# A change to a kernel

A Trainium2 kernel in raw Bass. Each change is traced through the code before it is run; then its result is given, and at the end why.

## The inputs

From the reference program:

~~~python
kernel_name = 'mk_xattn_seq_d4_seqx_r8_4c3444'
~~~

The reference program's inputs, by name, type and shape:

~~~text
x: float32 [8, 128, 256]
ctx_2048: float32 [8, 128, 256]
mask_BxS2_ik0: int32 [8, 128]
mask_BxS2_bf1: bool [8, 128]
mask_Bx1x2048_bf1: bool [8, 1, 256]
L0_xattn_Wqkv0: float32 [3072, 128]
L0_xattn_Wqkv1: float32 [3072, 128]
L0_xattn_Winj0: float32 [3072, 128]
L0_xattn_Winj1: float32 [3072, 128]
L0_xattn_Wo: float32 [128, 1024]
L0_xattn_bo: float32 [128]
L0_xattn_r_w_bias: float32 [16, 64]
L1_xattn_q_w: float32 [256, 256]
L1_xattn_q_b: float32 [256]
L1_xattn_kv_w: float32 [256, 512]
L1_xattn_kv_b: float32 [512]
L1_xattn_out_w: float32 [256, 256]
L1_xattn_out_b: float32 [256]
L1_xattn_postnorm_w: float32 [256]
L1_xattn_mlp_w1: float32 [256, 1024]
L1_xattn_mlp_b1: float32 [1024]
L1_xattn_mlp_w2: float32 [1024, 256]
L1_xattn_mlp_b2: float32 [256]
L2_xattn_ln1_w: float32 [256]
L2_xattn_ln1_b: float32 [256]
L2_xattn_q_w: float32 [256, 256]
L2_xattn_q_b: float32 [256]
L2_xattn_k_w: float32 [256, 256]
L2_xattn_k_b: float32 [256]
L2_xattn_v_w: float32 [256, 256]
L2_xattn_v_b: float32 [256]
L2_xattn_cproj_w: float32 [256, 256]
L2_xattn_cproj_b: float32 [256]
L2_xattn_ln2_w: float32 [256]
L2_xattn_ln2_b: float32 [256]
L2_xattn_fc_w: float32 [256, 1024]
L2_xattn_fc_b: float32 [1024]
L2_xattn_proj_w: float32 [1024, 256]
L2_xattn_proj_b: float32 [256]
L3_xattn_Wq: float32 [128, 128]
L3_xattn_bq: float32 [128]
L3_xattn_Wk: float32 [128, 128]
L3_xattn_bk: float32 [128]
L3_xattn_Wv: float32 [128, 128]
L3_xattn_bv: float32 [128]
~~~

## The kernel

This version passes the check below. Parts that the changes do not touch are left out, as marked.

~~~python
from contextlib import ExitStack
import concourse.bass as bass
from concourse import mybir
from concourse.alu_op_type import AluOpType as ALU
F32 = mybir.dt.float32
BF16 = mybir.dt.bfloat16
I32 = mybir.dt.int32
U8 = mybir.dt.uint8
ACT = mybir.ActivationFunctionType
AX_X = mybir.AxisListType.X
P = 128
B = 8
D = 256
NH = 16
HG = 4
NG = NH // HG
# ... lines 17 to 19 left out
GELU_A = 0.044715
# ... lines 21 to 26 left out
for _name, _n in (("vb1", D), ("ob1", D), ("pw", D), ("b2", D), ("ln1w", D), ("ln1b", D), ("vb2", D),
                  ("cb", D), ("ln2w", D), ("ln2b", D), ("pb", D), ("bv", P)):
    ROWS[_name] = (sum(n for _, n in ROWS.values()), _n)
NROWS = sum(n for _, n in ROWS.values())
# ... lines 31 to 55 stand in the diff
    with ExitStack() as stack:
        def sb(name, shape, dt=F32):
            return stack.enter_context(nc.sbuf_tensor(name, shape, dt))
        def ps(name):
            return stack.enter_context(nc.psum_tensor(name, [P, 512], F32))
        def sem(name):
            return stack.enter_context(nc.semaphore(name))
        MX = [ps(f"MX{i}") for i in range(2)]
        SC = [ps(f"SC{i}") for i in range(2)]
        PV = [ps(f"PV{i}") for i in range(2)]
        GP = [ps(f"GP{i}") for i in range(2)]
        W0 = sb("W0", [P, 6, 4, 512])
        WO = sb("WO", [P, 8, P])
        W1QK = sb("W1QK", [P, 2, 2, D])
        W1V = sb("W1V", [P, 2, D])
        W1O = sb("W1O", [P, NG, D])
        W2QKV = sb("W2QKV", [P, 3, 2, D])
        W2O = sb("W2O", [P, NG, D])
        WA = sb("WA", [P, 2, 1024])
# ... lines 75 to 78 left out
        ident = sb("ident", [P, P])
        identb = sb("identb", [P, P], BF16)
        hmask = sb("hmask", [P, 8 + 16])
# ... lines 82 to 86 left out
        A0 = work[:, 0:8 * D].rearrange("p (c l) -> p c l", l=D)
        Q12 = work[:, 0:NH * P].rearrange("p (h l) -> p h l", l=P)
        Q3 = work[:].rearrange("p (h l) -> p h l", l=D)
        X, T, G = (work[:, 1024 * i:1024 * i + 1024] for i in range(3))
# ... lines 91 to 94 left out
        hT = sb("hT", [P, 2, D])
        Q0 = sb("Q0", [P, NH, D])
        K0 = sb("K0", [P, 8, D])
        K0b = sb("K0b", [P, 2, 2, D], BF16)
        Qb = sb("Qb", [P, 2, HG, D], BF16)
        V0 = sb("V0", [P, 2, 1024])
# ... lines 101 to 105 left out
        U3 = sb("U3", [P, NG, D])
        x0, lat, junk, rec = (U3[:, i, :] for i in range(4))
        K1 = sb("K1", [P, 2, D])
        K1b = sb("K1b", [P, 2, D], BF16)
        V1 = sb("V1", [P, 2, NH, 32])
        K2 = sb("K2", [P, 2, P])
        K2b = sb("K2b", [P, 2, P], BF16)
        V2 = sb("V2", [P, NH, 32])
        K3 = sb("K3", [P, D])
        K3b = sb("K3b", [P, D], BF16)
        V3 = V1
        den = rec[:, 0:P]
        Ax = sb("Ax", [P, NG, P])
# ... lines 119 to 121 left out
        xa = sb("xa", [P, D])
        xb = sb("xb", [P, D])
        oT = sb("oT", [P, 2, P])
        x1 = sb("x1", [P, D])
# ... lines 126 to 136 left out
        b2row = sb("b2row", [P, P], BF16)
        b3row = sb("b3row", [P, D], BF16)
# ... lines 139 to 144 left out
        scratch = nc.dram_tensor("scratch", [P, NG, D], F32, kind="Internal").ap()
        def col(name, i=0):
            return cols[:, COLS[name][0] + i:COLS[name][0] + i + 1]
        def colrange(name, a, b):
            return cols[:, COLS[name][0] + a:COLS[name][0] + b]
        def row(name):
            return rows[:, ROWS[name][0]:ROWS[name][0] + ROWS[name][1]]
        ld_w0 = [sem(f"ld_w0_{i}") for i in range(6)]
        ld_proj, ld_par, ld_rows, ld_wo, ld_w1, ld_w2, ld_w3, ld_mlp, ld_ctx, ld_res, ld_msk, ld_c3, st_u3, st_out = (
            sem(n) for n in ("ld_proj", "ld_par", "ld_rows", "ld_wo", "ld_w1", "ld_w2", "ld_w3", "ld_mlp", "ld_ctx",
                             "ld_res", "ld_msk", "ld_c3", "st_u3", "st_out"))
        const_p, const_v = sem("const_p"), sem("const_v")
        mx_full = [sem(f"mx_full{i}") for i in range(2)]
        gp_full = [sem(f"gp_full{i}") for i in range(2)]
# ... lines 159 to 168 stand in the diff
        (s_msk, s_xm, s_nst, s_ninv, s_xn, s_v, s_std, s_o3) = (
            sem("s_" + n) for n in ("msk", "xm", "nst", "ninv", "xn", "v", "std", "o3"))
        v_step, p_step, f_step, v_apart, p_apart = (
            sem(n) for n in ("v_step", "p_step", "f_step", "v_apart", "p_apart"))
# ... lines 173 to 176 left out
        class Order:
# ... lines 178 to 182 left out
            def bank_taken(self, name):
# ... lines 184 to 186 left out
                if n < 0:
                    name, k = (PROJ[n], 0) if is_first(self.b) else (BODY[n], self.b - 1)
                else:
                    name = self.names[n]
# ... lines 191 to 197 stand in the diff
            return Order(LAST if is_last(b) else BODY, b * (len(BODY) // 2) + len(PROJ) // 2, b)
        prologue = Order(PROJ, 0, None)
        def mx_bank_taken(b, n):
            L, g, u = MX_UNITS[n - 2]
            k = b - 1 if n < 2 else b
            if u == "T":
                return nmT_ready, 16 * k + 4 * L + g + 1
# ... lines 205 to 213 stand in the diff
            eng.wait_ge(s, value)
        class Apart:
            def __init__(self, eng, scratch, s, per_batch):
                self.eng, self.scratch, self.s, self.per_batch = eng, scratch, s, per_batch
            def begin(self, b):
                self.b, self.n = b, 0
            def wait(self, *waits):
                for s, v in waits:
                    wait(self.eng, s, v)
                wait(self.eng, self.s, self.b * self.per_batch + self.n)
                self.eng.tensor_tensor(self.scratch, half[:], half[:], ALU.add).then_inc(self.s, 1)
                self.n += 1
            def end(self):
                assert self.n == self.per_batch, self.n
        class Chain:
            def __init__(self, eng, s, per_batch):
                self.eng, self.s, self.per_batch = eng, s, per_batch
            def begin(self, b):
                self.b, self.n = b, 0
            def step(self, instruction, apart=None):
                instruction.then_inc(self.s, 1)
                self.n += 1
                if apart is not None:
                    apart.wait((self.s, self.b * self.per_batch + self.n))
                else:
                    self.eng.wait_ge(self.s, self.b * self.per_batch + self.n)
# ... lines 240 to 246 left out
        def order_of_maxima(L):
            steps = STEPS[L]
            before = [[] for _ in range(NG * steps + 1)]
            for _, g, u in (unit for unit in MX_UNITS if unit[0] == L):
                at = g * steps - 1 if u == "T" else g * steps + u - steps - 1
                before[max(at, -1)].append((g, u))
            return before
# ... lines 254 to 268 left out
        def _(sp):
# ... lines 270 to 292 left out
            def body(b):
                wait(sp, s_V3, b)
                sp.dma_start(hT[:, :, 0:P], ctxT_in[b]).then_inc(ld_ctx, 16)
                sp.dma_start(uC[:], ctx_in[b]).then_inc(ld_ctx, 16)
                wait(sp, s_x0, b)
                sp.dma_start(zR[:], z_in[b]).then_inc(ld_res, 16)
                wait(sp, s_msk, N_MSK * b)
                sp.dma_start(m1row[0:1, :], mask1[b]).then_inc(ld_msk, 16)
                sp.dma_start(m1col[:], mask1[b].rearrange("o p -> p o")).then_inc(ld_msk, 16)
                sp.dma_start(m2row[0:1, :], mask2[b]).then_inc(ld_msk, 16)
                sp.dma_start(m2col[:], mask2[b].rearrange("o p -> p o")).then_inc(ld_msk, 16)
                sp.dma_start(m3row[:], mask3[b].to_broadcast([P, D])).then_inc(ld_msk, 16)
                for c in range(2):
# ... lines 306 to 312 stand in the diff
                    store_batch(b - 1)
                sp.wait_ge(s_x1, b + 1)
                load_mlp(w2a, w2b)
                if not is_last(b):
                    sp.wait_ge(s_x3, b + 1)
                    load_mlp(w1a, w1b)
                sp.wait_ge(s_U3, 2 * b + 2)
                sp.dma_start(scratch, U3[:]).then_inc(st_u3, 16)
                sp.wait_ge(st_u3, 16 * b + 16)
                for q in range(3):
                    for g in range(NG):
                        src = scratch.rearrange("(s r) g i -> g s r i", r=32)[g][:, 8 * q:8 * q + 8, :]
                        sp.dma_start(C3[32 * g:32 * g + 32, q, :], src).then_inc(ld_c3, 16)
            every_batch(sp, body)
            store_batch(B - 1)
            sp.wait_ge(st_out, 16 * B)
        @block.tensor
        def _(pe):
# ... lines 331 to 337 stand in the diff
                if name[0] in "qk":
                    for c in range(2):
                        piece, at = divmod((2 * i + c + (8 if name[0] == "k" else 0)) * P, 512)
                        pe.wait_ge(ld_w0[piece], 16)
                        for s in range(2):
                            dst = GP[bank][:, c * D + s * P:c * D + s * P + P]
                            pe.matmul(dst, W0[:, piece, 2 * s, at:at + P], zP[:, s * P:s * P + P],
                                      start=True, stop=False)
                            mm = pe.matmul(dst, W0[:, piece, 2 * s + 1, at:at + P], uP[:, s * P:s * P + P],
                                           start=False, stop=True)
                else:
# ... lines 349 to 351 left out
                    mm = pe.matmul(GP[bank][:], uP[:, s * P:s * P + P], W0[:, 4 + w, 2 * s + 1, :],
                                   start=False, stop=True)
                mm.then_inc(gp_full[bank], 1)
            def maxima_pass(b, L, Kb, mrow, ready):
# ... lines 356 to 364 left out
                def maxima(g, u):
                    n = MX_UNITS.index((L, g, u))
                    dst = MX[n % 2]
                    wait(pe, *mx_bank_taken(b, n))
                    if mrow is not None:
                        keys = mrow.shape[1]
                        pe.matmul(dst[:].rearrange("p (a k) -> p a k", k=keys), sel[:, HG, :],
                                  mrow.unsqueeze(1).to_broadcast([P, 512 // keys, keys]), start=True, stop=False,
                                  skip_group_check=True)
                    if L in (0, 3):
                        parts = [(HG * g + u, s) for s in range(2)]
                    else:
                        per = HG // steps
                        parts = [(HG * g + per * u + j, 0) for j in range(per)]
                    w = 512 // len(parts)
                    for j, (h, s) in enumerate(parts):
                        mm = pe.matmul(dst[:, j * w:j * w + w], Qb[:, g % 2, h % HG, s * P:s * P + P], Kb(h),
                                       start=mrow is None, stop=True, skip_group_check=True)
                    mm.then_inc(mx_full[n % 2], 1)
                def shift_rows(g):
                    n = MX_UNITS.index((L, g, "T"))
                    rows_out = MX[n % 2][:].bitcast(BF16)
                    wait(pe, *mx_bank_taken(b, n))
                    pe.wait_ge(nm_ready, 16 * b + 4 * L + g + 1)
                    for s in range(halves):
                        mm = pe.transpose(rows_out[0:8, s * P:s * P + P], nm[:, g % 2, s, :], identb[:])
                    mm.then_inc(mx_full[n % 2], 1)
                def make(g, u):
                    if u == "T":
                        shift_rows(g)
                    else:
                        if u == 0:
# ... lines 397 to 403 stand in the diff
                    heads, kc, w = unit_heads(L, g, u)
                    wait(pe, p_ready, SC_N * b + n - 1)
                    if u == 0:
                        pe.wait_ge(nmT_ready, 16 * b + 4 * L + g + 1)
                    for j, h in enumerate(heads):
                        dst = SC[n % 2][:, j * w:j * w + w]
                        pe.matmul(dst, sel[:, h % HG, :], nmT[:, g % 2, 0:w], start=True, stop=False,
                                  skip_group_check=True)
                        mm = pe.matmul(dst, K(h)[:, kc * P:kc * P + P], Qf(h), start=False, stop=True,
                                       skip_group_check=True)
                    mm.then_inc(sc_full, 1)
                def pv(g, u):
                    n = SC_BASE[L] + g * steps + u
                    heads, kc, w = unit_heads(L, g, u)
# ... lines 418 to 422 left out
                    for j, h in enumerate(heads):
                        if L == 0:
                            dst, v = PV[m % 2][64 * j:64 * j + 64, 0:D], V[:, kc, h * 64:h * 64 + 64]
                        else:
                            s = 32 * (h % HG)
                            dst, v = PV[m % 2][s:s + 32, at:at + w], V(h, kc)
                        mm = pe.matmul(dst, v, Pr[:, n % 4, j * w:j * w + w], start=(kc == 0),
                                       stop=(kc == 1 or L == 2), skip_group_check=True)
                    mm.then_inc(pv_done, 1)
                def denominator(c):
                    pe.wait_ge(ps_ready, 8 * b + c + 1)
                    for j in range(2):
                        mm = pe.matmul(PV[c % 2][64 * j:64 * j + 64, D:2 * D], ones[:],
                                       Psum[:, c % 2, j * D:j * D + D], start=True, stop=True,
                                       skip_group_check=True)
                    mm.then_inc(den_done, 1)
                def out_chunk(c):
                    bank, n = o.at("wo")
                    if c == 0:
                        pe.wait_ge(*o.bank_taken("wo"))
                        pe.wait_ge(ld_wo, 16)
                    pe.wait_ge(s_A0, 8 * b + c + 1)
                    mm = pe.matmul(GP[bank][:, 0:D], WO[:, c, :], A0[:, c, :], start=(c == 0), stop=(c == 7),
                                   skip_group_check=True)
# ... lines 447 to 459 stand in the diff
                        beside(n)
                    if L == 0 and n % 2 and n >= 3:
# ... lines 462 to 472 left out
            def maxima0(b):
                return maxima_pass(b, 0, lambda h: K0b[:, h // HG % 2, h // 2 % 2, :], None, [])
            def body(b):
                o = order_of(b)
                def fill(*names):
                    if not is_last(b):
                        for name in names:
                            project(name, o, b + 1)
                def begin(name, *ready):
                    bank, n = o.at(name)
                    pe.wait_ge(*o.bank_taken(name))
                    for s, v in ready:
                        pe.wait_ge(s, v)
                    return GP[bank], gp_full[bank]
                def transpose_pair(name, src, ready):
                    g, full = begin(name, ready)
                    for c in range(2):
                        mm = pe.transpose(g[:, c * P:c * P + P], src[:, c * P:c * P + P], ident[:])
                    mm.then_inc(full, 1)
                def heads_T(name, W, rhs, width, *ready):
                    g, full = begin(name, *ready)
                    for m in range(2):
                        for c in range(2):
                            mm = pe.matmul(g[:, m * width:m * width + width], W[:, c, m * P:m * P + P], rhs(c),
                                           start=(c == 0), stop=(c == 1), skip_group_check=True)
                    mm.then_inc(full, 1)
                def slots_out(name, W, which):
                    g, full = begin(name)
                    for s in range(NG):
                        pe.wait_ge(s_Ax, 8 * b + 4 * which + s + 1)
                        mm = pe.matmul(g[:, 0:D], Ax[:, s, :], W[:, s, :], start=(s == 0), stop=(s == NG - 1))
                    mm.then_inc(full, 1)
                def mlp_in(name, *ready):
                    g, full = begin(name, *ready)
                    for j in range(4):
                        f = 4 * int(name[1]) + j
                        for c in range(2):
                            mm = pe.matmul(g[:, j * P:j * P + P], WA[:, c, f * P:f * P + P], oT[:, c, :],
                                           start=(c == 0), stop=(c == 1), skip_group_check=True)
                    mm.then_inc(full, 1)
                def mlp_out(name, which):
                    g, full = begin(name)
                    for f in range(8):
                        if f % 4 == 0:
# ... lines 517 to 588 stand in the diff
            for name in PROJ:
                project(name, prologue, 0)
            for unit in early_maxima(None):
                maxima0(0)(*unit)
            every_batch(pe, body)
        @block.scalar
        def _(act):
            def take(o, name):
                bank, n = o.at(name)
                act.wait_ge(gp_full[bank], n + 1)
                return GP[bank]
# ... lines 600 to 614 left out
            def cast(b, L, g):
                j = 4 * L + g - 2
                k, j = (b - 1, j + 16) if j < 0 else (b, j)
                wait(act, mx_done, SC_N * k + SC_BASE[j // 4] + (j % 4 + 1) * STEPS[j // 4])
                dst = Qb[:, g % 2]
                if L == 0:
                    act.wait_ge(s_K0, 4 * b + g + 1)
                    act.activation(K0b[:, g % 2], K0[:, 2 * g:2 * g + 2, :], ACT.Copy)
# ... lines 623 to 637 stand in the diff
                    n += SC_BASE[L]
                    act.wait_ge(sc_full, SC_N * b + n + 1)
                    wait(act, pv_done, SC_N * b + n - 3)
                    if 4 <= n < 20:
                        act.wait_ge(ps_ready, 8 * b + (n - 4) // 2 + 1)
                    bias = {0: 0.0, 1: bcol[:, kc:kc + 1], 2: bcol[:, 2:3], 3: bcol[:, 3 + kc:4 + kc]}[L]
                    act.activation(Pr[:, n % 4, :], SC[n % 2][:], ACT.Exp, bias=bias, scale=scale)\
# ... lines 645 to 652 stand in the diff
                for n in range(NG * steps):
                    for g, u in order_of_maxima(L)[n]:
                        if u == "T":
                            shift_rows(b, L, g)
                    exp(n)
                    if (n + lead) % steps == 0 and 2 <= (n + lead) // steps < NG:
                        cast(b, L, (n + lead) // steps)
                    if after:
                        after(n)
            def std3(b):
                act.wait_ge(s_v, b + 1)
                wait(act, st_out, 16 * b)
                act.activation(C3[:, 3, :], C3[:, 1, :], ACT.Sqrt).then_inc(s_std, 1)
            def mlp(b, which, between):
# ... lines 667 to 673 stand in the diff
                    act.wait_ge(s_T, 4 * b + 2 * which + i + 1)
                    act.activation(T[:, h], T[:, h], ACT.Tanh, scale=GELU_C).then_inc(s_th, 1)
            def body(b):
                o = order_of(b)
                def fill(*names):
                    if not is_last(b):
                        for name in names:
                            project(name, o)
# ... lines 682 to 719 stand in the diff
                    act.activation(U3[:, 2 * i:2 * i + 2, :].rearrange("p g i -> p (g i)"), PV[(PV_BASE[3] + i) % 2][:],
                                   ACT.Copy).then_inc(s_U3, 1)
                def after(n):
# ... lines 723 to 742 left out
        def _(dve):
# ... lines 744 to 746 left out
            def take(o, name):
                bank, n = o.at(name)
                dve.wait_ge(gp_full[bank], n + 1)
                return GP[bank]
# ... lines 751 to 759 left out
            def maxima(b, L, g, u):
# ... lines 761 to 766 left out
                if halves == 2:
                    dst, a = mx[:, g % 2, :, u], 2
                else:
                    a = HG // steps
                    dst = mx[:, g % 2, 0, a * u:a * u + a]
                dve.tensor_reduce(dst, MX[n % 2][:].rearrange("p (a k) -> p a k", a=a), AX_X, ALU.max,
                                  negate=True).then_inc(mx_done, 1)
                if u == steps - 1:
                    m, hi, lo = mx[:, g % 2, 0:halves], nm[:, g % 2, 0:halves, 0:4], nm[:, g % 2, 0:halves, 4:8]
                    dve.wait_ge(mx_done, SC_N * b + SC_BASE[L] + (g + 1) * steps)
# ... lines 777 to 786 stand in the diff
                    if after_step:
                        after_step(n)
            def quotient0(b, c):
                dve.wait_ge(den_done, 8 * b + c + 1)
                wait(dve, s_Ax, 8 * b) if c == 0 else dve.wait_ge(s_A0, 8 * b + c)
                chain.step(dve.reciprocal(rec, PV[c % 2][:, D:2 * D]))
                dve.tensor_tensor(A0[:, c, :], PV[c % 2][:, 0:D], rec, ALU.mult).then_inc(s_A0, 1)
            def quotient(b, L, g):
                bank = PV[(PV_BASE[L] + g) % 2][:, 0:P]
                used = NG * (L - 1) + g
                apart.wait((s_Ax, 8 * b + used) if used else (s_A0, 8 * b + 8),
                           (pv_done, SC_N * b + SC_BASE[L] + (g + 1) * STEPS[L]))
                chain.step(dve.stream_shuffle(den, bank, [16 + r % 16 for r in range(32)]))
                chain.step(dve.reciprocal(den, den))
# ... lines 801 to 810 stand in the diff
                at = HG * (i % 3)
                if i == 3:
                    dve.wait_ge(sc_full, SC_N * b + SC_BASE[3] + 4)
                dve.scalar_tensor_tensor(
                    out=Q3[:, at:at + HG, :], in0=g[:, 0:D].unsqueeze(1).to_broadcast([P, HG, D]),
                    scalar=col("bq"), in1=hmask[:, 8 + HG * i:8 + HG * i + HG].unsqueeze(2).to_broadcast([P, HG, D]),
                    op0=ALU.add, op1=ALU.mult).then_inc(s_Qx, 1)
            def mlp(b, o, names, bias, which):
                for i, name in enumerate(names):
                    g = take(o, name)
                    h = slice(512 * i, 512 * i + 512)
                    dve.tensor_tensor(X[:, h].rearrange("p (f k) -> p f k", k=P),
                                      g[:].rearrange("p (f k) -> p f k", k=P),
                                      colrange(bias, 4 * i, 4 * i + 4).unsqueeze(2).to_broadcast([P, 4, P]),
                                      ALU.add).then_inc(s_X, 1)
# ... lines 826 to 843 stand in the diff
                dve.tensor_tensor(xb[:], xb[:], row(bias), ALU.add).then_inc(s_xb, 1)
            def end3(b):
                ending.begin(b)
                dve.wait_ge(ld_c3, 16 * 3 * NG * (b + 1))
                ending.step(dve.reciprocal(C3[:, 2, :], C3[:, 2, :]))
                ending.step(dve.tensor_tensor(C3[:, 0, :], C3[:, 0, :], C3[:, 2, :], ALU.mult))
# ... lines 850 to 860 left out
            def body(b):
# ... lines 862 to 864 left out
                def fill(*names):
                    if not is_last(b):
                        for name in names:
                            project(name, o)
                def steps0(n):
                    if n == 4:
                        wait(dve, st_u3, 16 * b)
# ... lines 872 to 875 left out
                def v1(name, kc):
                    g = take(o, name)
                    dve.tensor_tensor(V1[:, kc, :, 0:16], g[:, 0:D].rearrange("p (h d) -> p h d", d=16),
                                      row("vb1").rearrange("p (h d) -> p h d", d=16), ALU.add).then_inc(s_V1, 1)
# ... lines 880 to 891 stand in the diff
                for c in range(2):
                    ins = dve.bn_aggr(stat0[:, 12 + 2 * c:14 + 2 * c], stat0[:, 6 * c:6 * c + 6])
                chain.step(ins)
                dve.tensor_scalar(stat0[:, 16:18], stat0[:, 13:16:2], 1e-5, None, ALU.add).then_inc(s_var0, 1)
                dve.wait_ge(s_pow0, b + 1)
                for c in range(2):
# ... lines 898 to 914 stand in the diff
                dve.wait_ge(s_res1, 2 * b + 1)
# ... lines 916 to 921 stand in the diff
                                         op1=ALU.mult).then_inc(s_xb, 1)
                mlp(b, o, ("m0", "m1"), "b1", 0)
                g = take(o, "w2")
# ... lines 925 to 935 stand in the diff
                g = take(o, "o2")
# ... lines 937 to 960 stand in the diff
                apart.end()
            dve.memset(Q0[:], 0.0)
            dve.memset(nmT[:], 0.0)
            dve.memset(V1[:], 1.0)
            dve.memset(V2[:], 1.0)
# ... lines 966 to 1038 left out
    ident = np.eye(P, dtype=np.float32)
    p = np.arange(P)
    hmask = np.concatenate([p[:, None] // 16 == np.arange(8)[None], p[:, None] // 8 == np.arange(16)[None]], axis=1)
# ... lines 1042 to 1070 left out
    ident, hmask, sel = launch_constants(np)
# ... lines 1072 to 1096 left out
~~~

## The check

Each version is built for the chip and then run in the instruction-level simulator with its race detector on. The run must end, and the outputs must be finite and agree with the reference within bounds. A version can fail by a data race, a semaphore race, a deadlock, NaN or inf, wrong values, a read of memory that it has not written, or a refusal by the build. The simulator fills memory that was never written with NaN and refuses most reads of bytes that still belong to an earlier tile.

## Change 1, to the kernel above

~~~diff
--- before.py
+++ after.py
@@ -31,25 +31,25 @@
 STEPS = {0: 4, 1: 2, 2: 1, 3: 4}
 SC_BASE = {0: 0, 1: 16, 2: 24, 3: 28}
 SC_N = 44
-PV_BASE = {0: 0, 1: 8, 2: 12, 3: 16}
-PV_N = 18
+PV_BASE = {0: 0, 1: 10, 2: 14, 3: 18}
+PV_N = 20
 MX_UNITS = [(L, g, u) for L in range(4) for g in range(NG) for u in [*range(STEPS[L]), "T"]]
 MX_N = len(MX_UNITS)
 N_MSK = 7
-V_STEPS = 8 + 2 + 8 * 2 + 4 + 8
+V_STEPS = 8 + 2 + 8 * 2 + 8
 P_STEPS = 7
 F_STEPS = 7
 PROJ = [f"qp{i}" for i in range(4)] + [f"kp{i}" for i in range(4)] + [f"vp{i}" for i in range(4)]
-BODY = ["wo", PROJ[0], "x0T", "v1c", PROJ[1], PROJ[2], "q1", "k1", "v1", PROJ[3], "lat", "o1", PROJ[4], PROJ[5],
-        "oT", "m0", "m1", "k2", PROJ[6], "w2", PROJ[7], PROJ[8], "yT", "q2", "v2", PROJ[9],
-        "o2", PROJ[10], "yT2", "n0", "n1", "k3", "v3", "w4", "q3", PROJ[11]]
+BODY = ["wo", "kp0", "kp1", "kp2", "q1", "k1", "v1", "v1c", "qp0", "o1", "qp1", "oT", "vp0", "m0", "m1", "k2",
+        "vp1", "w2", "qp2", "v2", "yT", "vp2", "q2", "kp3", "o2", "k3", "yT2", "v3", "n0", "n1", "vp3", "w4",
+        "q3", "qp3"]
 LAST = [u for u in BODY if u not in PROJ]
-TAKEN = {"wo": ("x0", 1, 1), "x0T": ("hT", 1, 1), "lat": ("lat", 1, 1),
-         "q1": ("Qx", 8, 2), "k1": ("K1", 1, 1), "v1c": ("V1", 2, 1), "v1": ("V1", 2, 2), "o1": ("xa", 2, 1), "oT": ("oT", 3, 1),
+TAKEN = {"wo": ("x0", 1, 1),
+         "q1": ("Qx", 12, 4), "k1": ("K1", 1, 1), "v1": ("V1", 2, 1), "v1c": ("V1", 2, 2), "o1": ("xa", 2, 1), "oT": ("oT", 3, 1),
          "m0": ("X", 4, 1), "m1": ("X", 4, 2), "k2": ("K2", 1, 1), "w2": ("x1", 1, 1), "yT": ("oT", 3, 2),
-         "q2": ("Qx", 8, 4), "v2": ("V2", 1, 1), "o2": ("xa", 2, 2), "k3": ("K3", 1, 1),
+         "q2": ("Qx", 12, 8), "v2": ("V2", 1, 1), "o2": ("xa", 2, 2), "k3": ("K3", 1, 1),
          "yT2": ("oT", 3, 3), "n0": ("X", 4, 3), "n1": ("X", 4, 4), "v3": ("v3", 1, 1), "w4": ("x3", 1, 1),
-         "q3": ("Qx", 8, 8)}
+         "q3": ("Qx", 12, 12)}
 TAKEN.update({u: ({"q": "Q0", "k": "K0", "v": "V0"}[u[0]], 4, int(u[-1]) + 1) for u in PROJ})
 def build(nc, z_in, ctxT_in, ctx_in, mask1, mask2, mask3, w0, wo, w1qk, w1v, w1o, w1a, w1b,
           w2qkv, w2o, w2a, w2b, w3, cols_in, rows_in, ident_in, hmask_in, sel_in, out):
@@ -159,10 +159,10 @@
         sc_full, pv_done, den_done = sem("sc_full"), sem("pv_done"), sem("den_done")
         mx_done, s_hi, nm_ready, nmT_ready, p_ready, ps_ready = (
             sem(n) for n in ("mx_done", "s_hi", "nm_ready", "nmT_ready", "p_ready", "ps_ready"))
-        (s_Q0, s_Qb, s_K0, s_V0, s_A0, s_x0, s_var0, s_pow0, s_lat, s_hT, s_Qx, s_K1, s_V1, s_K2,
-         s_V2, s_K3, s_v3, s_V3, s_Ax, s_U3) = (sem("s_" + n) for n in (
-             "Q0", "Qb", "K0", "V0", "A0", "x0", "var0", "pow0", "lat", "hT", "Qx", "K1", "V1", "K2",
-             "V2", "K3", "v3", "V3", "Ax", "U3"))
+        (s_Q0, s_Qb, s_K0, s_V0, s_A0, s_x0, s_x0T, s_var0, s_pow0, s_latT, s_lat, s_hT, s_Qx, s_K1, s_K1b, s_V1, s_K2,
+         s_K2b, s_V2, s_K3, s_K3b, s_v3, s_V3, s_Ax, s_U3) = (sem("s_" + n) for n in (
+             "Q0", "Qb", "K0", "V0", "A0", "x0", "x0T", "var0", "pow0", "latT", "lat", "hT", "Qx", "K1", "K1b", "V1", "K2",
+             "K2b", "V2", "K3", "K3b", "v3", "V3", "Ax", "U3"))
         (s_res1, s_res2, s_xa, s_ssq, s_var, s_pow, s_xb, s_oT, s_X, s_sq, s_T, s_th, s_G, s_x1, s_x3) = (
             sem("s_" + n) for n in ("res1", "res2", "xa", "ssq", "var", "pow", "xb", "oT", "X", "sq", "T", "th",
                                     "G", "x1", "x3"))
@@ -191,7 +191,7 @@
                     k = (0 if self.b is None else self.b + 1) if name in PROJ else self.b
                 tile, per_batch, count = TAKEN[name]
                 return by_tile[tile], per_batch * k + count
-        by_tile = {"x0": s_x0, "lat": s_lat, "hT": s_hT, "Qx": s_Qx, "K1": s_K1, "V1": s_V1,
+        by_tile = {"x0": s_x0,  "Qx": s_Qx, "K1": s_K1, "V1": s_V1,
                    "xa": s_xa, "oT": s_oT, "X": s_X, "K2": s_K2, "x1": s_x1, "V2": s_V2, "K3": s_K3,
                    "v3": s_v3, "x3": s_x3, "Q0": s_Q0, "K0": s_K0, "V0": s_V0}
         def order_of(b):
@@ -205,9 +205,13 @@
             return mx_done, SC_N * k + SC_BASE[L] + g * STEPS[L] + u + 1
         def pv_bank_taken(b, m):
             k, m = (b - 1, m + PV_N - 2) if m < 2 else (b, m - 2)
+            if m < 8:
+                return s_A0, 8 * k + m + 1
             if m < PV_BASE[1]:
-                return s_A0, 8 * k + m + 1
-            return (s_Ax, 8 * k + m - 7) if m < PV_BASE[3] else (s_U3, 2 * k + m - 15)
+                return (s_hT, k + 1) if m == 8 else (s_lat, k + 1)
+            if m < PV_BASE[3]:
+                return s_Ax, 8 * k + m - PV_BASE[1] + 1
+            return s_U3, 2 * k + m - PV_BASE[3] + 1
         def wait(eng, s, value):
             if isinstance(value, int) and value <= 0:
                 return
@@ -306,7 +310,8 @@
                     sp.dma_start(m3col[:, c:c + 1], mask3[b][:, c * P:c * P + P].rearrange("o p -> p o"))\
                         .then_inc(ld_msk, 16)
                 if not is_last(b):
-                    sp.wait_ge(s_V0, 4 * b + 4)
+                    for s in (s_Q0, s_K0, s_V0):
+                        sp.wait_ge(s, 4 * b + 4)
                     sp.dma_start(zP[:], z_in[b + 1]).then_inc(ld_proj, 16)
                     sp.dma_start(uP[:], ctx_in[b + 1]).then_inc(ld_proj, 16)
                 if not is_first(b):
@@ -331,7 +336,7 @@
             def project(name, o, k):
                 bank, n = o.at(name)
                 i = int(name[-1])
-                if name == PROJ[0]:
+                if name in ("qp0", "kp0"):
                     pe.wait_ge(ld_proj, 32 * k + 32)
                 if n >= 1 if isinstance(n, int) else True:
                     pe.wait_ge(*o.bank_taken(name))
@@ -397,7 +402,7 @@
                             ready_group(g)
                         maxima(g, u)
                 return make
-            def attention(b, o, L, make, K, Qf, V, between=None, beside=None):
+            def attention(b, o, L, make, K, Qf, V, v_ready, between=None, beside=None, amid=None):
                 steps = STEPS[L]
                 def scores(g, u):
                     n = SC_BASE[L] + g * steps + u
@@ -447,13 +452,17 @@
                     if c == 7:
                         mm.then_inc(gp_full[bank], 1)
                 if L != 0:
-                    for unit in order_of_maxima(L)[-1]:
-                        make(*unit)
+                    for g, u in order_of_maxima(L)[-1]:
+                        if (g, u) == (0, "T") and amid:
+                            amid()
+                        make(g, u)
                 units = [(g, u) for g in range(NG) for u in range(steps)]
                 for n, (g, u) in enumerate(units):
                     for unit in order_of_maxima(L)[n]:
                         make(*unit)
                     scores(g, u)
+                    if n == 2:
+                        pe.wait_ge(*v_ready)
                     if n >= 2:
                         pv(*units[n - 2])
                     if beside:
@@ -517,72 +526,78 @@
                             pe.wait_ge(s_G, 4 * b + 2 * which + f // 4 + 1)
                         mm = pe.matmul(g[:, 0:D], G[:, f * P:f * P + P], WB[:, f, :], start=(f == 0), stop=(f == 7))
                     mm.then_inc(full, 1)
-                pe.wait_ge(s_V0, 4 * b + 4)
-                attention(b, o, 0, maxima0(b), lambda h: K0[:, h // 2, :], lambda h: Q0[:, h, :], V0,
-                          lambda: fill(PROJ[0]))
-                transpose_pair("x0T", x0, (s_x0, b + 1))
-                def v1(name, kc, *ready):
-                    g, full = begin(name, *ready)
+                attention(b, o, 0, maxima0(b), lambda h: K0[:, h // 2, :], lambda h: Q0[:, h, :], V0, (s_V0, 4 * b + 4),
+                          lambda: fill("kp0"))
+                wait(pe, *pv_bank_taken(b, 8))
+                pe.wait_ge(s_x0, b + 1)
+                for c in range(2):
+                    mm = pe.transpose(PV[0][:, c * P:c * P + P], x0[:, c * P:c * P + P], ident[:])
+                mm.then_inc(s_x0T, 1)
+                fill("kp1", "kp2")
+                heads_T("q1", W1QK[:, 0], lambda c: hT[:, c, P:D], P, (s_hT, b + 1), (ld_w1, 48))
+                heads_T("k1", W1QK[:, 1], lambda c: hT[:, c, :], D, (ld_ctx, 32 * b + 32))
+                def v1(name, kc):
+                    g, full = begin(name)
                     for c in range(2):
                         mm = pe.matmul(g[:, 0:D], hT[:, c, kc * P:kc * P + P], W1V[:, c, :],
                                        start=(c == 0), stop=(c == 1))
                     mm.then_inc(full, 1)
-                v1("v1c", 0, (ld_ctx, 32 * b + 32), (ld_w1, 48))
-                fill(PROJ[1], PROJ[2])
-                heads_T("q1", W1QK[:, 0], lambda c: hT[:, c, P:D], P, (s_hT, b + 1), (ld_w1, 48))
-                heads_T("k1", W1QK[:, 1], lambda c: hT[:, c, :], D, (ld_ctx, 32 * b + 32))
                 v1("v1", 1)
-                fill(PROJ[3])
-                g, full = begin("lat")
-                for c in range(2):
-                    mm = pe.transpose(g[:, c * P:c * P + P], hT[:, c, P:D], ident[:])
-                mm.then_inc(full, 1)
+                def amid1():
+                    wait(pe, *pv_bank_taken(b, 9))
+                    for c in range(2):
+                        mm = pe.transpose(PV[1][:, c * P:c * P + P], hT[:, c, P:D], ident[:])
+                    mm.then_inc(s_latT, 1)
+                    v1("v1c", 0)
+                    fill("qp0")
                 make = maxima_pass(b, 1, lambda h: K1b[:, h // 8, :], b1row[:],
-                                   [(s_K1, b + 1), (s_V1, 2 * b + 2), (s_msk, N_MSK * b + N_MSK - 1)])
+                                   [(s_K1b, b + 1), (s_msk, N_MSK * b + N_MSK - 1)])
                 attention(b, o, 1, make, lambda h: K1[:, h // 8, :], lambda h: Q12[:, h, :],
-                          lambda h, kc: V1[:, kc, h, :])
+                          lambda h, kc: V1[:, kc, h, :], (s_V1, 2 * b + 2), amid=amid1)
                 slots_out("o1", W1O, 0)
-                fill(PROJ[4], PROJ[5])
+                fill("qp1")
                 transpose_pair("oT", xb, (s_xb, 3 * b + 1))
+                fill("vp0")
                 mlp_in("m0", (s_oT, 3 * b + 1), (ld_mlp, 64 * b + 32))
                 mlp_in("m1")
                 heads_T("k2", W2QKV[:, 1], lambda c: hT[:, c, 0:P], P, (ld_w2, 32))
-                fill(PROJ[6])
+                fill("vp1")
                 mlp_out("w2", 0)
-                fill(PROJ[7], PROJ[8])
-                transpose_pair("yT", xb, (s_xb, 3 * b + 2))
-                heads_T("q2", W2QKV[:, 0], lambda c: oT[:, c, :], P, (s_oT, 3 * b + 2))
+                fill("qp2")
                 g, full = begin("v2")
                 for c in range(2):
                     mm = pe.matmul(g[:, 0:D], hT[:, c, 0:P], W2QKV[:, 2, c, :], start=(c == 0), stop=(c == 1))
                 mm.then_inc(full, 1)
-                fill(PROJ[9])
-                make = maxima_pass(b, 2, lambda h: K2b[:, h // 8, :], b2row[:], [(s_K2, b + 1), (s_V2, b + 1)])
-                attention(b, o, 2, make, lambda h: K2[:, h // 8, :], lambda h: Q12[:, h, :], lambda h, kc: V2[:, h, :])
+                transpose_pair("yT", xb, (s_xb, 3 * b + 2))
+                fill("vp2")
+                heads_T("q2", W2QKV[:, 0], lambda c: oT[:, c, :], P, (s_oT, 3 * b + 2))
+                fill("kp3")
+                make = maxima_pass(b, 2, lambda h: K2b[:, h // 8, :], b2row[:], [(s_K2b, b + 1)])
+                attention(b, o, 2, make, lambda h: K2[:, h // 8, :], lambda h: Q12[:, h, :],
+                          lambda h, kc: V2[:, h, :], (s_V2, b + 1))
                 slots_out("o2", W2O, 1)
-                fill(PROJ[10])
-                transpose_pair("yT2", xb, (s_xb, 3 * b + 3))
-                mlp_in("n0", (s_oT, 3 * b + 3), (ld_mlp, 64 * b + 64))
-                mlp_in("n1")
                 g, full = begin("k3", (ld_w3, 16))
                 pe.matmul(g[:, 0:D], W3[:, 1, :], uC[:], start=True, stop=True).then_inc(full, 1)
+                transpose_pair("yT2", xb, (s_xb, 3 * b + 3))
                 g, full = begin("v3")
                 for kc in range(2):
                     mm = pe.matmul(g[:, kc * P:kc * P + P], uC[:, kc * P:kc * P + P], W3[:, 2, :],
                                    start=True, stop=True, skip_group_check=True)
                 mm.then_inc(full, 1)
+                mlp_in("n0", (s_oT, 3 * b + 3), (ld_mlp, 64 * b + 64))
+                mlp_in("n1")
+                fill("vp3")
                 mlp_out("w4", 1)
                 g, full = begin("q3", (s_x3, b + 1))
                 pe.matmul(g[:, 0:D], W3[:, 0, :], x3[:], start=True, stop=True).then_inc(full, 1)
-                fill(PROJ[11])
-                make = maxima_pass(b, 3, lambda h: K3b[:], b3row[:], [(s_K3, b + 1), (s_V3, b + 1)])
+                make = maxima_pass(b, 3, lambda h: K3b[:], b3row[:], [(s_K3b, b + 1)])
                 make0 = None if is_last(b) else maxima0(b + 1)
                 def beside(n):
                     if make0:
                         for unit in early_maxima(n):
                             make0(*unit)
                 attention(b, o, 3, make, lambda h: K3[:], lambda h: Q3[:, h % 12, :], lambda h, kc: V3[:, kc, h, :],
-                          beside=beside)
+                          (s_V3, b + 1), beside=beside, amid=lambda: fill("qp3"))
             pe.wait_ge(const_v, 1)
             pe.wait_ge(const_p, 1)
             pe.wait_ge(ld_par, 64)
@@ -623,15 +638,15 @@
                     act.wait_ge(s_Q0, 4 * b + g + 1)
                     src = Q0[:, HG * g:HG * g + HG, :]
                 elif L == 3:
-                    act.wait_ge(s_Qx, 8 * b + 5 + g)
+                    act.wait_ge(s_Qx, 12 * b + 9 + g)
                     src = Q3[:, HG * (g % 3):HG * (g % 3) + HG, :]
                 else:
-                    act.wait_ge(s_Qx, 8 * b + 2 * (L - 1) + g // 2 + 1)
+                    act.wait_ge(s_Qx, 12 * b + 4 * (L - 1) + g + 1)
                     dst, src = Qb[:, g % 2, :, 0:P], Q12[:, HG * g:HG * g + HG, :]
                 act.activation(dst, src, ACT.Copy).then_inc(s_Qb, 1)
             def early(b):
                 return [lambda: cast(b, 0, 0), lambda: cast(b, 0, 1), lambda: shift_rows(b, 0, 0)]
-            def attention(b, L, scale, after=None):
+            def attention(b, L, scale, after=None, amid=None, filling=None):
                 steps = STEPS[L]
                 def exp(n):
                     kc = unit_heads(L, *divmod(n, steps))[1]
@@ -645,8 +660,12 @@
                         .then_inc(p_ready, 1)
                 if L != 0:
                     cast(b, L, 0)
+                    if amid:
+                        amid()
                     cast(b, L, 1)
                     shift_rows(b, L, 0)
+                    if filling:
+                        filling()
                 lead = steps + 2 if steps == 1 else steps + 3
                 if steps < lead - steps:
                     cast(b, L, 2)
@@ -667,7 +686,7 @@
                 for i in range(2):
                     h = slice(512 * i, 512 * i + 512)
                     act.wait_ge(s_X, 4 * b + 2 * which + i + 1)
-                    act.activation(T[:, h], X[:, h], ACT.Square).then_inc(s_sq, 1)
+                    act.activation(T[:, h], X[:, h], ACT.Square, scale=GELU_A ** 0.5).then_inc(s_sq, 1)
                 between()
                 for i in range(2):
                     h = slice(512 * i, 512 * i + 512)
@@ -682,38 +701,39 @@
                 def turned(name, dst, s):
                     g = take(o, name)
                     act.activation(dst, g[:, 0:D].rearrange("p (c k) -> p c k", c=2), ACT.Copy).then_inc(s, 1)
-                def keys(name, K, Kb, bias, width, s):
+                def keys(name, K, Kb, bias, width, s, sb):
                     g = take(o, name)
-                    n = width and len(bias)
-                    for m in range(n):
-                        for dst in (K, Kb):
-                            ins = act.activation(dst(m), g[:, m * width:m * width + width], ACT.Identity, bias=bias[m])
+                    for m in range(len(bias)):
+                        ins = act.activation(K[:, m, :], g[:, m * width:m * width + width], ACT.Identity,
+                                             bias=bias[m])
                     ins.then_inc(s, 1)
+                    act.wait_ge(s, b + 1)
+                    act.activation(Kb, K, ACT.Copy).then_inc(sb, 1)
                 attention(b, 0, 0.125)
                 if not is_first(b):
                     std3(b - 1)
-                keys("k1", lambda m: K1[:, m, :], lambda m: K1b[:, m, :], [col("kb1", 0), col("kb1", 1)], D, s_K1)
-                g = take(o, "lat")
-                act.activation(lat, g[:, 0:D], ACT.Copy).then_inc(s_lat, 1)
-                attention(b, 1, 1.0 / 16)
+                fill("kp0", "kp1", "kp2")
+                def latents():
+                    act.wait_ge(s_latT, b + 1)
+                    act.activation(lat, PV[1][:, 0:D], ACT.Copy).then_inc(s_lat, 1)
+                attention(b, 1, 1.0 / 16, amid=lambda: keys("k1", K1[:], K1b[:], [col("kb1", 0), col("kb1", 1)], D,
+                                                            s_K1, s_K1b), filling=latents)
                 act.wait_ge(s_xa, 2 * b + 1)
                 act.activation(junk, xa[:], ACT.Square, accum_out=stat[:, 0:1]).then_inc(s_ssq, 1)
-                fill(PROJ[4], PROJ[5])
                 turned("oT", oT[:], s_oT)
-                mlp(b, 0, lambda: keys("k2", lambda m: K2[:, m, :], lambda m: K2b[:, m, :],
-                                       [col("kb2", 0), col("kb2", 1)], P, s_K2))
-                fill(PROJ[6], PROJ[7], PROJ[8])
+                fill("vp0")
+                mlp(b, 0, lambda: keys("k2", K2[:], K2b[:], [col("kb2", 0), col("kb2", 1)], P, s_K2, s_K2b))
+                fill("vp1")
                 turned("yT", oT[:], s_oT)
-                fill(PROJ[9])
-                attention(b, 2, 0.25)
-                fill(PROJ[10])
+                fill("vp2")
+                attention(b, 2, 0.25, filling=lambda: fill("kp3"))
+                keys("k3", K3[:].unsqueeze(1), K3b[:].unsqueeze(1), [col("bk")], D, s_K3, s_K3b)
                 turned("yT2", oT[:], s_oT)
                 def squares():
                     act.wait_ge(s_v3, b + 1)
                     act.activation(V3[:, :, :, 8:16], V3[:, :, :, 0:8], ACT.Square).then_inc(s_V3, 1)
-                mlp(b, 1, lambda: keys("k3", lambda m: K3[:], lambda m: K3b[:], [col("bk")], D, s_K3))
-                squares()
-                fill(PROJ[11])
+                mlp(b, 1, squares)
+                fill("vp3")
                 def sums(i):
                     act.wait_ge(pv_done, SC_N * b + SC_BASE[3] + 8 * i + 8)
                     wait(act, st_u3, 16 * b)
@@ -777,10 +797,12 @@
                     dve.tensor_copy(hi, m).then_inc(s_hi, 1)
                     dve.wait_ge(s_hi, 16 * b + 4 * L + g + 1)
                     dve.tensor_tensor(lo, m, hi, ALU.subtract).then_inc(nm_ready, 1)
-            def attention(b, L, after_step=None):
+            def attention(b, L, after_step=None, amid=lambda: None):
                 if L != 0:
-                    for unit in order_of_maxima(L)[-1]:
-                        maxima(b, L, *unit)
+                    for g, u in order_of_maxima(L)[-1]:
+                        if (g, u) == (0, "T"):
+                            amid()
+                        maxima(b, L, g, u)
                 for n in range(NG * STEPS[L]):
                     for unit in order_of_maxima(L)[n]:
                         maxima(b, L, *unit)
@@ -801,10 +823,12 @@
                 dve.tensor_tensor(Ax[:, g, :], bank, den, ALU.mult).then_inc(s_Ax, 1)
             def blocks12(o, name, bias):
                 g = take(o, name)
-                for i in range(2):
+                for i in range(NG):
                     dve.scalar_tensor_tensor(
-                        out=Q12[:, 8 * i:8 * i + 8, :], in0=g[:, i * P:i * P + P].unsqueeze(1).to_broadcast([P, 8, P]),
-                        scalar=col(bias, i), in1=hmask[:, 0:8].unsqueeze(2).to_broadcast([P, 8, P]),
+                        out=Q12[:, HG * i:HG * i + HG, :],
+                        in0=g[:, i // 2 * P:i // 2 * P + P].unsqueeze(1).to_broadcast([P, HG, P]),
+                        scalar=col(bias, i // 2),
+                        in1=hmask[:, HG * (i % 2):HG * (i % 2) + HG].unsqueeze(2).to_broadcast([P, HG, P]),
                         op0=ALU.add, op1=ALU.mult).then_inc(s_Qx, 1)
             def block3(b, o, i):
                 g = take(o, "q3")
@@ -826,18 +850,19 @@
                 for i in range(2):
                     h = slice(512 * i, 512 * i + 512)
                     dve.wait_ge(s_sq, 4 * b + 2 * which + i + 1)
-                    chain.step(dve.tensor_scalar(T[:, h], T[:, h], GELU_A, 1.0, ALU.mult, ALU.add))
-                    dve.tensor_tensor(T[:, h], T[:, h], X[:, h], ALU.mult).then_inc(s_T, 1)
+                    dve.scalar_tensor_tensor(out=T[:, h], in0=T[:, h], scalar=1.0, in1=X[:, h], op0=ALU.add,
+                                             op1=ALU.mult).then_inc(s_T, 1)
                 for i in range(2):
                     h = slice(512 * i, 512 * i + 512)
                     dve.wait_ge(s_th, 4 * b + 2 * which + i + 1)
                     dve.scalar_tensor_tensor(out=G[:, h], in0=T[:, h], scalar=1.0, in1=X[:, h], op0=ALU.add,
                                              op1=ALU.mult).then_inc(s_G, 1)
-            def layer_norm(b, src, ready, w, bias, k):
+            def layer_norm(b, src, ready, w, bias, k, meanwhile=lambda: None):
                 dve.wait_ge(*ready)
                 chain.step(dve.bn_stats(stat[:, 8:14], src[:]), apart)
                 chain.step(dve.bn_aggr(stat[:, 14:16], stat[:, 8:14]))
                 dve.tensor_scalar(stat[:, 1:2], stat[:, 15:16], 1e-5, None, ALU.add).then_inc(s_var, 1)
+                meanwhile()
                 dve.wait_ge(s_pow, 3 * b + k)
                 chain.step(dve.tensor_scalar(xb[:], src[:], stat[:, 14:15], stat[:, 2:3], ALU.subtract, ALU.mult))
                 chain.step(dve.tensor_tensor(xb[:], xb[:], row(w), ALU.mult))
@@ -880,12 +905,12 @@
                 attention(b, 0, steps0)
                 for c in (6, 7):
                     quotient0(b, c)
-                fill(PROJ[0])
                 dve.wait_ge(ld_res, 16 * b + 16)
                 g = take(o, "wo")
                 dve.scalar_tensor_tensor(out=x0, in0=g[:, 0:D], scalar=col("bo"), in1=zR[:], op0=ALU.add,
                                          op1=ALU.add).then_inc(s_x0, 1)
-                g = take(o, "x0T")
+                dve.wait_ge(s_x0T, b + 1)
+                g = PV[0]
                 for c in range(2):
                     ins = dve.bn_stats(stat0[:, 6 * c:6 * c + 6], g[:, c * P:c * P + P])
                 chain.step(ins, apart)
@@ -898,17 +923,14 @@
                     ins = dve.tensor_scalar(hT[:, c, P:D], g[:, c * P:c * P + P], stat0[:, 12 + 2 * c:13 + 2 * c],
                                             stat0[:, 18 + c:19 + c], ALU.subtract, ALU.mult)
                 ins.then_inc(s_hT, 1)
-                v1("v1c", 0)
-                fill(PROJ[1], PROJ[2])
                 blocks12(o, "q1", "qb1")
                 v1("v1", 1)
-                fill(PROJ[3])
                 def steps1(n):
                     if n >= 4 and n % 2 == 0:
                         quotient(b, 1, (n - 4) // 2)
                     if n == 5 and not is_first(b):
                         output3(b - 1)
-                attention(b, 1, steps1)
+                attention(b, 1, steps1, lambda: (v1("v1c", 0), fill("qp0")))
                 quotient(b, 1, 2)
                 quotient(b, 1, 3)
                 g = take(o, "o1")
@@ -916,6 +938,7 @@
                 dve.tensor_tensor(xa[:], g[:, 0:D], res1[:], ALU.add).then_inc(s_xa, 1)
                 dve.wait_ge(s_ssq, b + 1)
                 dve.tensor_scalar(stat[:, 1:2], stat[:, 0:1], 1.0 / D, 1e-6, ALU.mult, ALU.add).then_inc(s_var, 1)
+                fill("qp1")
                 dve.wait_ge(s_pow, 3 * b + 1)
                 dve.wait_ge(s_xa, 2 * b + 1)
                 dve.scalar_tensor_tensor(out=xb[:], in0=xa[:], scalar=stat[:, 2:3], in1=row("pw"), op0=ALU.mult,
@@ -925,11 +948,13 @@
                 dve.wait_ge(s_res2, 2 * b + 1)
                 dve.scalar_tensor_tensor(out=x1[:], in0=g[:, 0:D], scalar=0.5, in1=res2[:], op0=ALU.mult,
                                          op1=ALU.add).then_inc(s_x1, 1)
-                layer_norm(b, x1, (s_x1, b + 1), "ln1w", "ln1b", 2)
+                def meanwhile():
+                    fill("qp2")
+                    g = take(o, "v2")
+                    dve.tensor_tensor(V2[:, :, 0:16], g[:, 0:D].rearrange("p (h d) -> p h d", d=16),
+                                      row("vb2").rearrange("p (h d) -> p h d", d=16), ALU.add).then_inc(s_V2, 1)
+                layer_norm(b, x1, (s_x1, b + 1), "ln1w", "ln1b", 2, meanwhile)
                 blocks12(o, "q2", "qb2")
-                g = take(o, "v2")
-                dve.tensor_tensor(V2[:, :, 0:16], g[:, 0:D].rearrange("p (h d) -> p h d", d=16),
-                                  row("vb2").rearrange("p (h d) -> p h d", d=16), ALU.add).then_inc(s_V2, 1)
                 attention(b, 2, lambda n: quotient(b, 2, n - 3) if n == 3 else None)
                 for g in (1, 2, 3):
                     quotient(b, 2, g)
@@ -937,24 +962,26 @@
                 dve.wait_ge(s_res1, 2 * b + 2)
                 dve.tensor_tensor(xa[:], g[:, 0:D], res1[:], ALU.add).then_inc(s_xa, 1)
                 layer_norm(b, xa, (s_xa, 2 * b + 2), "ln2w", "ln2b", 3)
-                mlp(b, o, ("n0", "n1"), "fcb", 1)
                 g = take(o, "v3")
                 dve.tensor_tensor(V3[:, :, :, 0:8], g[:, 0:D].rearrange("p (c h d) -> p c h d", c=2, d=8),
                                   row("bv").rearrange("p (h d) -> p h d", d=8).unsqueeze(1)
                                   .to_broadcast([P, 2, NH, 8]), ALU.add).then_inc(s_v3, 1)
+                mlp(b, o, ("n0", "n1"), "fcb", 1)
                 g = take(o, "w4")
                 dve.wait_ge(s_res2, 2 * b + 2)
                 dve.scalar_tensor_tensor(out=x3[:], in0=g[:, 0:D], scalar=0.5, in1=res2[:], op0=ALU.mult,
                                          op1=ALU.add).then_inc(s_x3, 1)
-                for i in range(3):
+                for i in range(2):
                     block3(b, o, i)
                 def steps3(n):
+                    if n == 0:
+                        fill("qp3")
                     if n == 3:
                         block3(b, o, 3)
                     if not is_last(b):
                         for unit in early_maxima(n):
                             maxima(b + 1, 0, *unit)
-                attention(b, 3, steps3)
+                attention(b, 3, steps3, lambda: block3(b, o, 2))
                 dve.wait_ge(s_nst, 3 * b + 3)
                 dve.reciprocal(stat[:, 7:8], stat[:, 6:7]).then_inc(s_ninv, 1)
                 chain.end()
~~~

### Trace

1. Hunks in order:
   - Constants: PV_BASE/PV_N shift by 2, V_STEPS drops 4, BODY is reordered (34 names), and TAKEN gets Qx at 12 per batch and v1/v1c swapped.
   - Five new semaphores: s_x0T, s_latT, s_K1b, s_K2b, s_K3b.
   - by_tile loses lat and hT; pv_bank_taken gains m = 8, 9.
   - SP waits for Q0, K0 and V0 before reloading zP/uP.
   - `project` waits ld_proj at qp0 and kp0.
   - PE attention gains v_ready and amid. The PE body moves x0T to PV[0] and latT to PV[1].
   - ACT: cast counts, amid/filling, scaled Square, keys split into K then Kb, new fill order.
   - DVE: amid, four-way blocks12, a shorter mlp, meanwhile, moved v1c/v2/v3 and fills.

2. GP order. BODY has 34 names, so 17 per bank; `b * (len(BODY) // 2)` stays consistent. PE issue order: wo, kp0, kp1, kp2, q1, k1, v1, then amid1 with v1c, qp0; o1, qp1, oT, vp0, m0, m1, k2, vp1, w2, qp2, v2, yT, vp2, q2, kp3, o2, k3, yT2, v3, n0, n1, vp3, w4, q3, qp3. This equals BODY name by name. With the projections dropped, the order equals LAST as well.

3. Does each bank wait name the right consumer? Index 2 (kp1) waits on wo, s_x0 b+1. Index 3 (kp2) waits kp0, s_K0 4(b+1)+1. Index 7 (v1c) waits k1. Index 8 (qp0) waits v1, s_V1 2b+1; the consumer now does v1 first, so the count is 1. Index 9 (o1) waits v1c, 2b+2. Index 25 (k3) waits kp3, s_K0 4(b+1)+4. Index 27 (v3) waits k3. Index 32 (q3) waits vp3. All match.

4. A suspicious case is n < 0: `(BODY[n], self.b - 1)` with BODY[-1] = "qp3" gives s_Q0 4(b-1)+4 = 4b, while the projection made in body b-1 brings s_Q0 to 4b+4. Does kp0 overwrite GP[1] before DVE has read qp3? In attention 0, `cast` for g = 3 has `act.wait_ge(s_Q0, 4 * b + g + 1)` = 4b+4, and increments s_Qb. The PE groups wait on that cast through ready_group, whose body is left out, and the group 3 scores follow those maxima. `between` comes in the left-out tail, with wo. In the last batch q1 at index 1 comes after the whole attention. The order is carried by that chain.

5. The removed `pe.wait_ge(s_V0, 4 * b + 4)`: who reads V0 early? Only pv, and `if n == 2: pe.wait_ge(*v_ready)` stands before `if n >= 2: pv`. Layer 2 has four units, so n = 2 occurs there too. For layers 1, 2 and 3, v_ready is s_V1 2b+2, s_V2 b+1, s_V3 b+1. Closed.

6. zP/uP reload: SP now waits all three counts at 4b+4. Each follows the projection's evacuation, hence its matmul reads. kp0, now first in the body, waits ld_proj 32(b+1)+32; later projections follow on PE.

7. PV numbering. m = 8 waits m-2 = 6: s_A0 8b+7, the reader of PV[0] for c = 6. m = 9: s_A0 8b+8. m = 10 (layer 1, g 0, PV[0]): s_hT b+1, DVE's last read of x0T. m = 11: s_lat b+1, ACT's read of PV[1]. m = 12: s_Ax 8b+1. m = 18: 8b+7. m = 19: 8b+8. Next batch m = 0: s_U3 2k+1; m = 1: 2k+2. Bank parity is kept, as 20 is even. No two engines meet in a PV bank, which the Trainium skill's PSUM page says raises a collision error.

8. Deadlock around amid in layer 1? order_of_maxima(1)[-1] is (0,0), (0,1), (0,T), (1,0).
   - PE maxima need s_K1b and the cast of group 0. ACT does cast(1,0), then keys k1 with its own s_K1 wait, then K1b, then cast(1,1), which needs only s_Qx 12b+2 and layer 0 maxima.
   - PE then does latT, v1c, qp0, then T. DVE after (0,1) takes v1c and qp0. ACT shift_rows waits T, then latents.
   - PE pv of g = 1 waits s_lat later. No cycle.

9. Layer 3: [-1] is (0,0..3), (0,T), (1,0). block3 0 and 1 precede; cast(3,1) needs 12b+10, available. block3(2) comes in amid, qp3 at steps3(0). qp3 waits w4's s_x3, already met by q3. block3(3) keeps its sc_full wait before slot 0 is reused. Layer 2: ACT takes kp3 after shift_rows, and PE issued kp3 before the layer. It then takes k3, which PE issues after o2, needing DVE quotients. Closed.

10. Qx counts: blocks12 makes 4 each, block3 4: total 12. cast waits 12b+g+1, 12b+4+g+1, 12b+9+g. Operand: in0 g[:, i//2*P], hmask columns 4(i%2)..+4, Q12 heads 4i..4i+4. The same head map as two blocks of 8.

11. mlp: Square with scale sqrt(a) gives a·x², then (T+1)·X. Same value. Four chain steps go, V_STEPS falls 4. A `chain.end()` count agrees. The scalar engine computes func(scale·in) as the Trainium skill's ScalarE page states.

12. Overwrites. kp0 into K0 by ACT follows exp(15), which saw all layer 0 scores. qp0 into Q0 by DVE follows den_done. V3 shares V1: DVE writes v3 after layer 2, when the layer 1 pv is finished. s_V3 now rises earlier, releasing SP to load hT and uC; k3 and v3, the last uC readers, precede s_v3. hT's last 0:P readers (k2, v2) are earlier. V2 in meanwhile follows the former layer 2. X/T/G for n0 follow layer 2's scores; the work-area aliasing of Q12 holds.

13. meanwhile: DVE takes qp2 and v2 before waiting s_pow; PE issues w2, qp2, v2, then yT waiting xb. qp2's bank needs vp1 from ACT, after the first mlp, which needs no DVE work beyond mlp. No cycle. qp1 similarly sits between s_var and s_pow, and vp0 needs it while PE has already issued oT.

14. K0b-style keys: `K3[:].unsqueeze(1)` gives K[:, 0, :] with width D; Kb copy matches in shape. ACT's same-engine read waits s_K3. PE score reads of K follow Kb's semaphore.

15. Weighing: the riskiest new access is PE writing PV[0] and PV[1] with x0T and latT, closed by s_A0 8b+7 / 8b+8 before and s_hT / s_lat after. Left-out pieces (the Pool block, the tail of attention 0) remain the residual risk. Nothing printed leads to a failure; the forecast is a pass.

Verdict before the run: it passes the check (chance of passing: 80 in 100).

### Result

The version passed the check.

## Why change 1 passed

A near version deadlocked:

~~~text
DeadlockException: Deadlock detected!
simulate(): machine quiescent with 28 timeline(s) still parked — deadlock:
  core 0 I-1064: parked on SemWait { wait: SyncWait { sync_type: semaphore, id: 154, ant_name: Some("s_K3"), wait_mode: sem_ge_imm, wait_value: Some(1), wait_reg: None }, receive_overhead_ns: 29 }
  core 0 I-3698: parked on SemWait { wait: SyncWait { sync_type: semaphore, id: 168, ant_name: Some("s_X"), wait_mode: sem_ge_imm, wait_value: Some(3), wait_reg: None }, receive_overhead_ns: 8 }
[cut]
~~~

From that version to this one:

~~~diff
--- before.py
+++ after.py
@@ -728,10 +728,10 @@
                 fill("vp2")
                 attention(b, 2, 0.25, filling=lambda: fill("kp3"))
+                keys("k3", K3[:].unsqueeze(1), K3b[:].unsqueeze(1), [col("bk")], D, s_K3, s_K3b)
                 turned("yT2", oT[:], s_oT)
                 def squares():
                     act.wait_ge(s_v3, b + 1)
                     act.activation(V3[:, :, :, 8:16], V3[:, :, :, 0:8], ACT.Square).then_inc(s_V3, 1)
-                mlp(b, 1, lambda: (keys("k3", K3[:].unsqueeze(1), K3b[:].unsqueeze(1), [col("bk")], D, s_K3, s_K3b),
-                                   squares()))
+                mlp(b, 1, squares)
                 fill("vp3")
                 def sums(i):
~~~

The fragile place is the GP bank cycle at the end of layer 2. PE issues k3, yT2, v3, n0, n1. k3 and v3 are indices 25 and 27 of `BODY`, so they share GP[1], and `TAKEN["k3"]` makes v3's `begin` wait for s_K3 at b+1. Only ACT's `keys("k3", ...)` raises s_K3.

This version calls it right after `attention(b, 2, 0.25, filling=lambda: fill("kp3"))`, before `turned("yT2", oT[:], s_oT)` and `mlp(b, 1, squares)`. At that point it needs only k3 itself, so v3 gets its bank.

The near version called `keys("k3", ...)` inside `mlp`'s `between()`, behind two Squares. The first of these waits for s_X at 4b+2·1+0+1, which is 3 for b = 0. DVE raises that count from n0, and PE issues n0 after v3. DVE also takes v3 before `mlp(b, o, ("n0", "n1"), "fcb", 1)`.

The message's s_K3 wait with value 1 is likely PE at v3, and its s_X wait with value 3 likely ACT at the first Square; the message names no engines. The rule comes from the code: a bank's release must not sit, on its engine's queue, behind a wait that needs a later user of that bank.

The trace in hindsight. The forecast was right. Steps 3 and 9 carry the deciding place: "Index 27 (v3) waits k3" is the edge, and step 9 has ACT taking k3 straight after layer 2. The trace never joined them to ACT's s_X wait in `mlp`, so the cycle of the near version was not tested; step 13 did that kind of test only for the first mlp, for yT and for qp1 with vp0.

Recounted: 34 names, v3 at 27, Qx 12 per batch, `V_STEPS` 38 to 34.

Step 4 rested on ready_group and the left-out tail of attention 0, steps 8 and 9 partly on ACT's left-out shift_rows. The pass settles step 4's stale wait value 4b for the simulated run only; the chip was not run.

To carry over. When units sharing a rotating PSUM bank are reordered, check for each unit that the engine emptying the bank's previous user does so before it waits on anything produced from a later unit, here K3's evacuation before the wait on s_X.
